# Graph attention, routed experts, relational convolution and a final expert layer

A Trainium2 kernel in Tile, and a series of changes to it. Each change is traced through the code, then its result is given.

The kernel normalises node rows, projects them into `H_tab`, and walks edge groups that gather rows, form attention terms and add one-hot matmul sums into the `ring` buffer. Between the groups, `fill` resumes four queues of generators: `take` drains ring blocks into `xr`, `route` picks one expert per node and scatters rows into `x_sort`, `experts` runs the small networks into `y_sort`, and `products` gathers those rows back and forms the products for `T_tab`. A step that yields `None` counts as waiting; any other value charges the budgets in `left`. Python order of the yields fixes the code order, the pools hand out slots, and generated semaphores order the engines. Afterwards the relational layer gathers `T_tab` into `acc` and a last expert layer writes `out`.

## The inputs

The reference program's inputs, by name, type and shape:

~~~text
x: float32 [6250, 256]
src: int32 [100000]
dst: int32 [100000]
edge_type_16: int32 [100000]
edge_weight1: float32 [100000, 1]
L0_gnn_W: float32 [256, 8, 32]
L0_gnn_att_src: float32 [8, 32]
L0_gnn_att_dst: float32 [8, 32]
L0_gnn_bias: float32 [256]
L0_ffn_router_w: float32 [32, 256]
L0_ffn_router_b: float32 [32]
L0_ffn_W1: float32 [32, 256, 64]
L0_ffn_b1: float32 [32, 64]
L0_ffn_W2: float32 [32, 64, 256]
L0_ffn_b2: float32 [32, 256]
L1_gnn_weight: float32 [16, 256, 256]
L1_ffn_Wr: float32 [256, 8]
L1_ffn_br: float32 [8]
L1_ffn_W1: float32 [8, 256, 512]
L1_ffn_b1: float32 [8, 512]
L1_ffn_W2: float32 [8, 512, 256]
L1_ffn_b2: float32 [8, 256]
L1_ffn_gamma: float32 [256]
L1_ffn_beta: float32 [256]
~~~

## The kernel

This version passes the check below. Parts that the changes do not touch are left out, as marked.

~~~python
import itertools
import math
from contextlib import ExitStack
import concourse.bass as bass
import concourse.tile as tile
from concourse import mybir
from concourse.bass import ds
from concourse.masks import make_identity
from concourse._compat import with_exitstack
F32 = mybir.dt.float32
I32 = mybir.dt.int32
AF = mybir.ActivationFunctionType
ALU = mybir.AluOpType
AX = mybir.AxisListType
DVE = mybir.EngineType.DVE
SP = mybir.EngineType.SP
ACT = mybir.EngineType.Activation
PSUM = bass.MemoryType.PSUM
DRAM = bass.MemoryType.DRAM
P = 128
D = 256
KC = D // P
HEADS = 8
HD = D // HEADS
NEG_SLOPE = 0.2
LN_EPS = 1e-5
T = 8
GE = P * T
Q = 4
QW = P // Q
QT = T // Q
SAFE_RANGE = 60.0
BIG = 1e30
E1 = 32
H1 = 64
NREL = 16
E2 = 8
F2 = 512
CAPACITY_FACTOR = 1.25
# ... lines 40 to 68 left out
):
    nc = tc.nc
    N = x.shape[0]
    NG = src.shape[0]
    NT = (N + P - 1) // P
    TAIL = N - (NT - 1) * P
    NB = NT + 1
    HA = D + HEADS
    HW = HA + HEADS
    RING = 16
    CHUNKS = [(0, 6), (6, 22), (22, NT)]
    blocks = [(t, min(4, NT - 1 - t), P) for t in range(0, NT - 1, 4)]
    blocks.append((NT - 1, 1, TAIL))
    def row_parts(r):
        return [(0, r)] if r % 16 == 0 else [(0, r - r % 16), (r - r % 16, r)]
    def row_bcast(ap, n):
        return bass.AP(tensor=ap.tensor, offset=ap.offset, ap=[[0, P], [1, n]])
    const = ctx.enter_context(tc.tile_pool(name="const", bufs=1))
    dram = ctx.enter_context(tc.tile_pool(name="dram", bufs=1, space=DRAM))
    def node_dma(eng, sb, dr, t0, n, r, store):
        for lo, hi in row_parts(r):
            if n == 1:
                d = dr[t0 * P + lo : t0 * P + hi, :]
                s = sb[lo:hi, 0, :]
            else:
                d = dr[t0 * P : (t0 + n) * P, :].rearrange("(j p) c -> p j c", p=P)
                s = sb[:, :n, :]
            eng.dma_start(d, s) if store else eng.dma_start(s, d)
    def steps_of(a, b, w):
        full = min(b, NT - 1)
        cuts = sorted({a, full, *range(-(-a // w) * w, full, w)})
        r = [(t, u - t, P) for t, u in zip(cuts, cuts[1:])]
        return r + [(NT - 1, 1, TAIL)] if b == NT else r
    ident = const.tile([P, P], F32, name="ident")
    make_identity(nc, ident)
    iota = const.tile([P, P], F32, name="iota")
    nc.gpsimd.iota(iota, pattern=[[1, P]], base=0, channel_multiplier=0,
                   allow_small_or_imprecise_dtypes=True)
    pcol = const.tile([P, 2], F32, name="pcol")
    nc.gpsimd.iota(pcol, pattern=[[P, 2]], base=0, channel_multiplier=1,
                   allow_small_or_imprecise_dtypes=True)
    ones = const.tile([P, P], F32, name="ones")
    nc.vector.memset(ones, 1.0)
    eps = const.tile([P, 1], F32, name="eps")
    nc.vector.memset(eps, LN_EPS)
    src_i = const.tile([P, T, NG], I32, name="src_i")
    idx1 = const.tile([P, T, NG], I32, name="idx1")
    ew_sb = const.tile([P, T, NG], F32, name="ew_sb")
    dst_f = const.tile([P, T, NG], F32, name="dst_f")
    rlm = const.tile([P, T, NG], F32, name="rlm")
    lob = const.tile([P, NG], F32, name="lob")
    qnode = const.tile([P, NG], F32, name="qnode")
    qrow = const.tile([P, NG], F32, name="qrow")
    qlo = const.tile([1, Q, NG], I32, name="qlo")
    win = const.tile([P, 3, NG], F32, name="win")
    meta = const.tile([1, 3, NG], I32, name="meta")
    flags = const.tile([1, 3], I32, name="flags")
    adsh = const.tile([P, NB, 2 * HEADS], F32, name="adsh")
    nc.vector.memset(adsh, 0.0)
    es_mt = ExitStack()
    mt = es_mt.enter_context(tc.tile_pool(name="mt", bufs=1)).tile([P, NB, HEADS], F32, name="mt")
    H_tab = dram.tile([N, HW], F32, name="H_tab")
    ad_tab = dram.tile([NB * P, 2 * HEADS], F32, name="ad_tab")
    T_tab = dram.tile([N, NREL, D], F32, name="T_tab")
    W2C = KC * H1
    B1C = W2C + D
    w_tab = dram.tile([E1, P, B1C + 4], F32, name="w_tab")
    x1_tab = dram.tile([N, 2 * D], F32, name="x1_tab")
    x2_tab = dram.tile([N, D], F32, name="x2_tab")
    class Chunk:
        def __init__(self, a, b, x_sort=None):
# ... lines 140 to 142 left out
            if x_sort is None:
                self.x_sort = dram.tile([self.xt * P, 2 * D], F32, name=f"x_sort{a}_{b}")
            self.y_sort = dram.tile([self.xt * P, D], F32, name=f"y_sort{a}_{b}")
# ... lines 146 to 149 left out
    def bcast_row(psum, sb, col, k, name):
        diag = sb.tile([k, k], F32, name=name + "_d")
        nc.vector.tensor_scalar(diag, ident[:k, :k], col, None, op0=ALU.mult)
        ps = psum.tile([P, k], F32, name=name + "_p")
        nc.tensor.matmul(ps, lhsT=ones[:k, :], rhs=diag, start=True, stop=True)
        return ps
    def window(pool, base, o, n):
        bi = pool.tile([P, n], I32, name="w_bi")
        nc.vector.tensor_copy(bi, base)
        lo = pool.tile([P, n], I32, name="w_lo")
        nc.vector.tensor_single_scalar(lo, bi, P - 1, op=ALU.bitwise_and)
        bk = pool.tile([P, n], I32, name="w_bk")
        nc.vector.tensor_single_scalar(bk, bi, 7, op=ALU.arith_shift_right)
        lof = pool.tile([P, n], F32, name="w_lof")
# ... lines 164 to 166 left out
        bf = pool.tile([P, n], F32, name="w_bf")
# ... lines 168 to 171 left out
    def window_rows(pool, d, di, o, base, n):
        dm = pool.tile([P, n * T], I32, name="w_dm")
        nc.vector.tensor_single_scalar(dm, di, P - 1, op=ALU.bitwise_and)
        off = pool.tile([P, n, T], F32, name="w_off")
# ... lines 176 to 183 left out
    with tc.tile_pool(name="prep", bufs=1) as prep, tc.tile_pool(name="prep_p", bufs=1, space=PSUM) as prep_p:
        nat = {}
        for name, a, dt in (("dst", dst, I32), ("src", src, I32), ("rel", rel, I32), ("ew", ew, F32)):
            nat[name] = prep.tile([NG, GE], dt, name="n_" + name)
            nc.sync.dma_start(nat[name], a.rearrange("g p t -> g (p t)"))
        dgf = prep.tile([NG, GE], F32, name="dgf")
        nc.vector.tensor_copy(dgf, nat["dst"])
        mm = prep.tile([NG, Q + 3], F32, name="mm")
        mx4 = prep.tile([NG, Q], F32, name="mx4")
        nc.vector.tensor_reduce(mx4, dgf.rearrange("g (q e) -> g q e", q=Q), AX.X, ALU.max)
        pad = prep.tile([NG, GE], F32, name="pad")
# ... lines 195 to 201 left out
        sp = prep.tile([NG, 2], F32, name="sp")
# ... lines 203 to 207 left out
        dq = prep.tile([NG, Q + 3, NG], F32, name="dq")
        for i in range(Q + 3):
            nc.vector.tensor_scalar(dq[:, i, :], ident[:NG, :NG], mm[:, i : i + 1], None, op0=ALU.mult)
        plo = prep_p.tile([P, Q + 1, NG], F32, name="plo")
        nc.tensor.matmul(plo, lhsT=ones[:NG, :], rhs=dq[:, : Q + 1, :], start=True, stop=True)
        phi = prep_p.tile([P, 2, NG], F32, name="phi")
        nc.tensor.matmul(phi, lhsT=ones[:NG, :], rhs=dq[:, Q + 1 :, :], start=True, stop=True)
        pqn = prep_p.tile([P, NG], F32, name="pqn")
        wide = prep.tile([NG, Q, QW], F32, name="wide")
        nc.vector.tensor_copy(wide, mm[:, :Q].rearrange("g (q o) -> g q o", o=1).to_broadcast([NG, Q, QW]))
        nc.tensor.matmul(pqn, lhsT=wide.rearrange("g q w -> g (q w)"), rhs=ident[:NG, :NG], start=True, stop=True)
        lo4 = prep.tile([P, Q, NG], F32, name="lo4")
# ... lines 220 to 222 left out
        ri = prep.tile([P, 2], I32, name="ri")
        nc.vector.tensor_copy(ri, pcol)
        nc.vector.tensor_single_scalar(ri, ri, QW - 1, op=ALU.bitwise_and)
        rf = prep.tile([P, 2], F32, name="rf")
        nc.vector.tensor_copy(rf, ri)
        nc.vector.tensor_scalar(qnode, pqn, rf[:, 0:1], None, op0=ALU.add)
        qi = prep.tile([P, NG], I32, name="qi")
# ... lines 230 to 232 left out
        df = prep.tile([1, NG], F32, name="df")
        nc.vector.tensor_tensor(df, phi[0:1, 0, :], lob[0:1, :], ALU.subtract)
        dfi = prep.tile([1, NG], I32, name="dfi")
        nc.vector.tensor_copy(dfi, df)
        nc.vector.tensor_single_scalar(meta[:, 2, :], dfi, 7, op=ALU.arith_shift_right)
        mx1 = prep.tile([1, 1], F32, name="mx1")
# ... lines 239 to 243 left out
        srf = prep.tile([NG, GE], F32, name="srf")
        nc.vector.tensor_copy(srf, nat["src"])
        i1f = prep.tile([NG, GE], F32, name="i1f")
        nc.vector.scalar_tensor_tensor(i1f, nat["src"], float(NREL), nat["rel"], op0=ALU.mult, op1=ALU.add)
        for a, o in ((dgf, dst_f), (srf, src_i), (i1f, idx1), (nat["ew"], ew_sb)):
            for h in range(2):
                w = T // 2
                pt = prep_p.tile([P, w, NG], F32, name="pt", bufs=2)
# ... lines 252 to 263 left out
    def ln_stats(pool, get, n, r, tag):
        mv = pool.tile([P, 4, 2], F32, name="mv" + tag)
        for j in range(n):
            st = pool.tile([P, 6], F32, name="st" + tag)
            nc.vector.bn_stats(st[:r, :], get(j))
            nc.vector.bn_aggr(mv[:r, j, :], st[:r, :])
        sd = pool.tile([P, 4], F32, name="sd" + tag)
        nc.scalar.activation(sd[:r, :n], mv[:r, :n, 1], AF.Sqrt, bias=eps[:r, :])
        rs = pool.tile([P, 4], F32, name="rs" + tag)
        nc.vector.reciprocal(rs[:r, :n], sd[:r, :n])
        return mv, rs
    def ln_block(pool, get, put, n, r, tag):
        mv, rs = ln_stats(pool, get, n, r, tag)
        for j in range(n):
            nc.vector.tensor_scalar(put(j), get(j), mv[:r, j, 0:1], rs[:r, j : j + 1],
                                    op0=ALU.subtract, op1=ALU.mult)
    def transpose_block(psum, pool, get, n, r, bufs):
        xT = pool.tile([P, KC, 4 * P], F32, name="xT", bufs=bufs)
        nn = (n - 1) * P + r
        for k in range(KC):
            pt = psum.tile([P, 4 * P], F32, name="pt")
# ... lines 285 to 291 left out
    with tc.tile_pool(name="ga", bufs=2) as pa, tc.tile_pool(name="ga1", bufs=1) as pa1, \
            tc.tile_pool(name="ga_p", bufs=2, space=PSUM) as pp:
        wa = pa1.tile([P, KC, D + 3 * HEADS], F32, name="wa")
        nc.sync.dma_start(wa[:, :, :D], gat_w.rearrange("(k p) h d -> p k (h d)", p=P))
        for i, a in enumerate((att_src, att_dst)):
            ab = pa1.tile([P, D], F32, name=f"ab{i}")
            nc.sync.dma_start(ab, row_bcast(a, D))
            for k in range(KC):
                wt = pa1.tile([P, D], F32, name="wt", bufs=2)
# ... lines 301 to 305 left out
        mx = pa1.tile([P, 2 * HEADS], F32, name="mx")
        nc.vector.memset(mx, -3e38)
        for t0, n, r in blocks:
            xin = pa.tile([P, 4, D], F32, name="xin", bufs=3)
            node_dma(nc.sync, xin, x, t0, n, r, False)
            x0 = pa.tile([P, 4, D], F32, name="x0")
            ln_block(pa, lambda j: xin[:r, j, :], lambda j: x0[:r, j, :], n, r, "a")
            xT = transpose_block(pp, pa, lambda j: x0[:r, j, :], n, r, 2)
            hb = pa.tile([P, 4, HW], F32, name="hb")
            for j in range(n):
                ph = pp.tile([P, D + 3 * HEADS], F32, name="ph")
# ... lines 317 to 325 left out
        pm = pp.tile([2 * HEADS, P], F32, name="pm", bufs=1)
        nc.tensor.transpose(pm, mx, ident)
        mc = pa1.tile([2 * HEADS, 1], F32, name="mc")
        nc.vector.tensor_reduce(mc, pm, AX.X, ALU.max)
        pb = bcast_row(pp, pa1, mc, 2 * HEADS, "amax")
        ar = pa1.tile([P, 2 * HEADS], F32, name="ar")
        nc.vector.tensor_copy(ar, pb)
        nc.vector.tensor_copy(mt, ar[:, None, :HEADS].to_broadcast([P, NB, HEADS]))
        rg = pa1.tile([1, HEADS], F32, name="rg")
        nc.vector.tensor_add(rg, ar[0:1, :HEADS], ar[0:1, HEADS:])
        rg1 = pa1.tile([1, 2], F32, name="rg1")
# ... lines 337 to 340 left out
    class Group:
        def __init__(self, pool, g, dynamic):
# ... lines 343 to 349 left out
            ii = pool.tile([P, 2, T], I32, name="d_ii")
            fw = pool.tile([P, 2, T], F32, name="d_fw")
            for o, a in ((ii[:, 0], src_i), (ii[:, 1], idx1), (fw[:, 0], dst_f), (fw[:, 1], ew_sb)):
                nc.vector.tensor_copy(o.rearrange("p (t o) -> p t o", o=1), a[:, :, ds(g, 1)])
            self.di = pool.tile([P, T], I32, name="d_di")
            nc.vector.tensor_copy(self.di, fw[:, 0, :])
            self.base = pool.tile([P, 1], F32, name="d_base")
# ... lines 357 to 360 left out
        def next_window(self):
            rl = self.pool.tile([P, 1, T], F32, name="d_rl")
            window_rows(self.pool, self.dst, self.di, rl, self.base, 1)
            self.rl = rl[:, 0, :]
            w = self.pool.tile([P, 3, 1], F32, name="d_win")
            self.bk = window(self.pool, self.base, w, 1)
            self.win = lambda i: w[:, i, :]
        def block(self, ring=False):
            b = self.bk[0:1, 0:1] if self.dynamic else meta[0:1, int(ring), self.g : self.g + 1]
            return nc.values_load(b, engines=(DVE,), min_val=0, max_val=RING - 1 if ring else NT - 1,
                                  skip_runtime_bounds_check_because="every window begins at or before a node")
        def gather(self, table, idx, width, name, bufs):
            hs = self.pool.tile([P, T, width], F32, name=name, bufs=bufs)
# ... lines 374 to 378 left out
        def onehot(self, weighted):
            n = P if self.dynamic else QW
            oh = self.pool.tile([P, T, n], F32, name="oh")
            column = lambda a: a.rearrange("p (t o) -> p t o", o=1).to_broadcast([P, T, n])
            nc.vector.tensor_tensor(oh, iota[:, None, :n].to_broadcast([P, T, n]), column(self.rl), ALU.is_equal)
            if weighted:
                nc.vector.tensor_tensor(oh, oh, column(self.w), ALU.mult)
            return oh
        def load_dst(self):
            n = GE if self.dynamic else QT * P
            self.db = self.pool.tile([P, n], I32, name="db", bufs=1 if self.dynamic else 2)
            if self.dynamic:
                nc.sync.dma_start(self.db, dst_rows[ds(self.g, 1), :].to_broadcast([P, GE]))
                return
            for q in range(Q):
                nc.scalar.dma_start(self.db[q * QW : (q + 1) * QW, :],
                                    bass.AP(tensor=dst.tensor, offset=dst.offset + self.g * GE + q * n,
                                            ap=[[0, QW], [1, n]]))
        def load_terms(self, aw):
            for q in range(Q):
                r = nc.values_load(qlo[0:1, q, self.g : self.g + 1], engines=(SP,), min_val=0, max_val=N - 1,
                                   skip_runtime_bounds_check_because="at most N - 1 by the minimum")
                nc.sync.dma_start(aw[q * QW : (q + 1) * QW, q, :], ad_tab[ds(r, QW), :])
            self.aw = aw
        def onehot_t(self):
            n = T if self.dynamic else QT
            oT = self.pool.tile([P, n, P], F32, name="oT")
# ... lines 406 to 409 left out
        def mult(self, psum, oh, vals, width):
            ps = psum.tile([P, 512], F32, name="agg")
            for t in range(T):
                nc.tensor.matmul(ps[:, :width], lhsT=oh[:, t, :], rhs=vals[:, t, :width], start=t == 0, stop=t == T - 1)
            return ps
        def quarters(self, psum, oh, vals, width):
            ps = psum.tile([P, 512], F32, name="qagg")
            for u in range(QT):
                for q in range(Q):
                    t = q * QT + u
                    nc.tensor.matmul(ps[q * QW : (q + 1) * QW, :width], lhsT=oh[:, t, :], rhs=vals[:, t, :width],
                                     start=u == 0, stop=u == QT - 1)
            return ps
        def leave(self, ps, width):
            qs = self.pool.tile([P, width], F32, name="qs")
            nc.scalar.copy(qs, ps[:, :width])
            pl = self.pool.tile([P, P], F32, name="pl")
            nc.vector.tensor_scalar(pl, iota, qrow[:, self.g : self.g + 1], None, op0=ALU.is_equal)
            return qs, pl
        def place(self, psum, parts, width):
            qs, pl = parts
            ps = psum.tile([P, 512], F32, name="agg")
            nc.tensor.matmul(ps[:, :width], lhsT=pl, rhs=qs, start=True, stop=True)
            return ps
        def add(self, ps, width, acc, ring=False):
            b = self.block(ring)
            for w in range(2):
                a = acc[:, ds(b + w, 1), :width].rearrange("p o c -> p (o c)")
                nc.vector.scalar_tensor_tensor(a, ps[:, :width], self.win(w), a, op0=ALU.mult, op1=ALU.add)
    def gat_rows(gr):
        return gr.gather(H_tab[:, :], gr.idx0, HW, "hs", 1 if gr.dynamic else 4)
    def gat_dest(gr):
        oT = gr.onehot_t()
        if not gr.dynamic:
            return oT, gr.aw
        b = gr.block()
        aw = gr.pool.tile([P, 2 * HEADS], F32, name="aw")
        nc.vector.tensor_scalar(aw, adsh[:, ds(b, 1), :].rearrange("p o c -> p (o c)"), gr.win(0), None, op0=ALU.mult)
        nc.vector.scalar_tensor_tensor(aw, adsh[:, ds(b + 1, 1), :].rearrange("p o c -> p (o c)"), gr.win(1), aw,
                                       op0=ALU.mult, op1=ALU.add)
        return oT, aw
    def gat_pick(gr, parts, psum):
        oT, aw = parts
        pq = psum.tile([P, 512], F32, name="pe")
        ex = pq[:, T * 2 * HEADS : T * 3 * HEADS].rearrange("p (t h) -> p t h", t=T)
        if gr.dynamic:
            pe = pq[:, : T * 2 * HEADS].rearrange("p (t h) -> p t h", t=T)
            for t in range(T):
                nc.tensor.matmul(pe[:, t, :], lhsT=oT[:, t, :], rhs=aw, start=True, stop=True)
            return pe, ex
        w = Q * 2 * HEADS
        for u in range(QT):
            nc.tensor.matmul(pq[:, u * w : (u + 1) * w], lhsT=oT[:, u, :], rhs=aw.rearrange("p q h -> p (q h)"),
                             start=True, stop=True)
        return pq[:, : QT * w].rearrange("p (u q h) -> p q u h", u=QT, q=Q), ex
    def gat_terms(gr, hs, dest):
        pe, ex = dest
        z = gr.pool.tile([P, T, 2 * HEADS], F32, name="z")
        split = (lambda a: a) if gr.dynamic else (lambda a: a.rearrange("p (q u) h -> p q u h", u=QT))
        nc.vector.tensor_tensor(split(z), split(hs[:, :, D:]), pe, ALU.add)
        dz = gr.pool.tile([P, T, HEADS], F32, name="dz")
        nc.vector.tensor_tensor(dz, z[:, :, :HEADS], z[:, :, HEADS:], ALU.max)
        if gr.dynamic or gr.g == NG - 1:
            nc.vector.tensor_scalar_min(dz, dz, 0.0)
        nc.scalar.activation(ex, dz, AF.Exp)
        nc.scalar.copy(hs[:, :, D:HA], ex)
    def gat_scale(hs, dest):
        hv = hs[:, :, :D].rearrange("p t (h d) -> p t h d", h=HEADS)
        pv = dest[1].rearrange("p t (h o) -> p t h o", o=1)
        nc.vector.tensor_tensor(hv, hv, pv.to_broadcast([P, T, HEADS, HD]), ALU.mult)
# ... lines 480 to 486 left out
    def rgcn_rows(gr):
        return gr.gather(T_tab.rearrange("n r o -> (n r) o"), gr.idx1, D, "ts", 1 if gr.dynamic else 4)
    def rgcn_whole(gr, psum, acc):
        hs = rgcn_rows(gr)
        gr.add(gr.mult(psum, gr.onehot(True), hs, D), D, acc)
# ... lines 492 to 501 left out
    def flag(i):
        return nc.values_load(flags[0:1, i : i + 1], min_val=0, max_val=NT,
                              skip_runtime_bounds_check_because="a flag")
    def own_max(gr, psum):
# ... lines 506 to 509 left out
        mk = gr.pool.tile([P, T * P], F32, name="mk")
        nc.vector.tensor_scalar(mk, oT.rearrange("p t e -> p (t e)"), 1.0, BIG, op0=ALU.subtract, op1=ALU.mult)
        m8 = gr.pool.tile([P, HEADS], F32, name="m8")
        for h in range(HEADS):
            pa = psum.tile([P, T * P], F32, name="pa")
# ... lines 515 to 517 left out
            tmp = gr.pool.tile([P, T * P], F32, name="tmp")
            nc.vector.tensor_tensor(tmp, pa, mk, ALU.add)
            nc.vector.tensor_reduce(m8[:, h : h + 1], tmp, AX.X, ALU.max)
        for w in range(2):
            off = gr.pool.tile([P, 1], F32, name="off")
            nc.vector.tensor_scalar(off, gr.win(w), 1.0, BIG, op0=ALU.subtract, op1=ALU.mult)
            mw = gr.pool.tile([P, HEADS], F32, name="mw")
# ... lines 525 to 527 left out
    with tc.If(flag(1) > 0):
        with tc.tile_pool(name="own", bufs=1) as po, tc.tile_pool(name="own_p", bufs=2, space=PSUM) as pp:
            nc.vector.memset(mt, -BIG)
            group_windows(po, lambda gr: own_max(gr, pp))
    with tc.tile_pool(name="sh", bufs=1) as ph:
        zt = ph.tile([P, NB, HEADS], F32, name="zt")
        nc.vector.tensor_tensor(zt, mt, adsh[:, :, :HEADS], ALU.add)
        sh = ph.tile([P, NB, HEADS], F32, name="sh")
# ... lines 536 to 541 left out
    class Flow:
        def __init__(self, es, bufs, psum_bufs):
            self.open, self.bufs = 0, 1
            self.ready = False
            enter = lambda name, **kw: es.enter_context(tc.tile_pool(name=name, **kw))
# ... lines 547 to 550 left out
            self.wr = self.c.tile([P, KC, NREL, D], F32, name="wr")
            self.gb = self.c.tile([P, D], F32, name="gb")
            self.rwT = self.c.tile([P, KC, E1], F32, name="rwT")
            self.rb = self.c.tile([P, E1], F32, name="rb")
            self.ecol = self.c.tile([P, E1], F32, name="ecol")
            self.before = self.c.tile([P, P], F32, name="before")
            self.hid = [self.c.tile([H1 + 1, 2, P], F32, name=f"hid{i}") for i in range(2)]
        def consts(self, zero):
            yield
            nc.vector.tensor_scalar(self.ecol, iota[:, :E1], float(-E1), None, op0=ALU.add)
            nc.vector.tensor_scalar(self.before, iota[:, :P], pcol[:, 0:1], None, op0=ALU.is_gt)
            for h in self.hid:
                nc.vector.memset(h[H1 : H1 + 1, :, :], 1.0)
            nc.sync.dma_start(self.gb, row_bcast(gat_bias, D))
            nc.sync.dma_start(self.rb, row_bcast(router_b, E1))
            rw = self.rt.tile([E1, D], F32, name="xs2", bufs=4)
            nc.sync.dma_start(rw, router_w)
            zr = self.rt.tile([P, 2 * D], F32, name="xs2", bufs=4)
            nc.vector.memset(zr, 0.0)
            pr = self.pb.tile([P, 512], F32, name="pb")
            for k in range(KC):
                nc.tensor.transpose(pr[:, k * E1 : (k + 1) * E1], rw[:, k * P : (k + 1) * P], ident[:E1, :E1])
            nc.vector.tensor_copy(self.rwT, pr[:, : KC * E1].rearrange("p (k e) -> p k e", k=KC))
            nc.sync.dma_start(w_tab.rearrange("e p w -> p e w"), zr[:, None, : B1C + 4].to_broadcast([P, E1, B1C + 4]))
            for k in range(KC):
                nc.sync.dma_start(w_tab[:, :, k * H1 : (k + 1) * H1], f1_w1[:, k * P : (k + 1) * P, :])
            nc.sync.dma_start(w_tab[:, :H1, W2C:B1C], f1_w2)
            nc.sync.dma_start(w_tab[:, H1, W2C:B1C], f1_b2)
            nc.sync.dma_start(w_tab[:, :H1, B1C], f1_b1)
            yield
            for c in range(zero.shape[0] // P):
                nc.sync.dma_start(zero[c * P : (c + 1) * P, :], zr)
                if c % 4 == 3:
                    yield
            self.ready = True
            for r in range(NREL):
                nc.sync.dma_start(self.wr[:, :, r, :], rel_w[r].rearrange("(k p) o -> p k o", p=P))
                if r % 2 == 1:
                    yield
        def norm(self, pool, get, put, n, r, tag, scalar):
            mv, rs = ln_stats(pool, get, n, r, tag)
            yield
            if scalar:
                nb = pool.tile([P, 4], F32, name="nb" + tag)
                nc.vector.scalar_tensor_tensor(nb[:r, :n], mv[:r, :n, 0], -1.0, rs[:r, :n], op0=ALU.mult, op1=ALU.mult)
            for j in range(n):
                if scalar:
                    nc.scalar.activation(put(j), get(j), AF.Identity, bias=nb[:r, j : j + 1], scale=rs[:r, j : j + 1])
                else:
                    nc.vector.tensor_scalar(put(j), get(j), mv[:r, j, 0:1], rs[:r, j : j + 1],
                                            op0=ALU.subtract, op1=ALU.mult)
        def take(self, ck, sums, ready):
            pool = self.rt
            for t0, n, r in steps_of(ck.a, ck.b, 4):
                while self.open == self.bufs:
                    yield None
                self.open += 1
                xr = pool.tile([P, 4, 2 * D], F32, name="xr", bufs=1)
                node_dma(nc.sync, xr[:, :, :D], x, t0, n, r, False)
                while not ready(t0 + n):
                    yield None
                blk = sums.block(t0, n, r)
                den = pool.tile([P, 4, HEADS], F32, name="den")
                nc.vector.tensor_scalar_max(den[:r, :n, :], blk[:, :, D:], 1e-36)
                nc.vector.reciprocal(den[:r, :n, :], den[:r, :n, :])
                o = xr[:r, :n, D:]
                for j in range(n):
                    nc.vector.tensor_tensor(
                        o[:, j, :].rearrange("p (h d) -> p h d", h=HEADS),
                        blk[:, j, :D].rearrange("p (h d) -> p h d", h=HEADS),
                        den[:r, j, :].rearrange("p (h o) -> p h o", o=1).to_broadcast([r, HEADS, HD]), ALU.mult)
                sums.clear(t0, n)
                nc.vector.tensor_tensor(o, o, self.gb[:r, None, :].to_broadcast([r, n, D]), ALU.add)
                nc.vector.scalar_tensor_tensor(xr[:r, :n, :D], o, 0.0, xr[:r, :n, :D], op0=ALU.max, op1=ALU.add)
                yield 0, 5.9
                for _ in self.norm(pool, lambda j: xr[:r, j, :D], lambda j: xr[:r, j, D:], n, r, "f", True):
                    yield 0, 2.6
                yield 0, 0.3
                node_dma(nc.sync, xr, x1_tab, t0, n, r, True)
                ck.taken.append(xr)
        def route(self, ck):
            pool, a = self.rt, ck.a
            nch = len(chunks)
            run = pool.tile([P, E1], F32, name="run", bufs=nch)
            nc.vector.memset(run, 0.0)
            me = pool.tile([P, ck.nt], F32, name="me", bufs=nch)
            nc.vector.memset(me, float(-E1))
            rsl = pool.tile([P, ck.nt], F32, name="rsl", bufs=nch)
            for i, (t0, n, r) in enumerate(steps_of(ck.a, ck.b, 4)):
                while len(ck.taken) <= i:
                    yield None
                xr = ck.taken[i]
                xT = pool.tile([P, KC, 4 * P], F32, name="xT", bufs=1)
                nn = (n - 1) * P + r
                for k in range(KC):
                    pt = self.pt.tile([P, 512], F32, name="pt") if k == 0 else self.pb.tile([P, 512], F32, name="pb")
# ... lines 647 to 649 left out
                self.open -= 1
                yield 1.6, 0
                pl = self.pb.tile([P, 512], F32, name="pb")
                for j in range(n):
# ... lines 654 to 656 left out
                lg = pool.tile([P, 4, E1], F32, name="lg")
                nc.vector.tensor_tensor(lg[:r, :n, :], pl[:r, : n * E1].rearrange("p (n e) -> p n e", n=n),
                                        self.rb[:r, None, :].to_broadcast([r, n, E1]), ALU.add)
                mxl = pool.tile([P, 4, 1], F32, name="mxl")
                nc.vector.tensor_reduce(mxl[:r, :n, :], lg[:r, :n, :], AX.X, ALU.max)
                eq = pool.tile([P, 4, E1], F32, name="eq", bufs=1)
# ... lines 663 to 668 left out
                oe = pool.tile([P, 4, E1], F32, name="oe", bufs=1)
                if r < P:
                    nc.vector.memset(oe, 0.0)
                nc.vector.tensor_tensor(oe[:r, :n, :], mer.to_broadcast([r, n, E1]), eb, ALU.is_equal)
                yield 2.0, 1.7
                pk = self.pb.tile([P, 512], F32, name="pb")
                w = n * E1
                nc.tensor.matmul(pk[:, :w], lhsT=self.before, rhs=oe[:, :n, :], start=True, stop=True)
                nc.tensor.matmul(pk[:, w : 2 * w], lhsT=ones, rhs=oe[:, :n, :], start=True, stop=True)
                rj = pool.tile([P, 4, E1], F32, name="rj", bufs=1)
                for j in range(n):
# ... lines 680 to 684 left out
                yield 0.6, 2.3
            def row(name, dt=F32):
                return pool.tile([P, E1], dt, name=name, bufs=1)
# ... lines 688 to 700 left out
            nc.vector.tensor_scalar(off, off, float(P), None, op0=ALU.mult)
            yield 0, 3.0
            slf = pool.tile([P, ck.nt], F32, name="slf", bufs=nch)
            for q0 in range(0, ck.nt, 4):
                n = min(4, ck.nt - q0)
                so = pool.tile([P, 4, E1], F32, name="lg")
# ... lines 707 to 712 left out
            ck.slot = pool.tile([P, ck.nt], I32, name="slot", bufs=nch)
# ... lines 714 to 716 left out
            cnt = pool.tile([P, 1], F32, name="cnt", bufs=1)
            nc.vector.tensor_reduce(cnt, le, AX.X, ALU.add)
            while not (ck.free() and self.ready):
                yield None
            def rows(j):
                r = P if a + j < NT - 1 else TAIL
                xs2 = pool.tile([P, 2 * D], F32, name="xs2", bufs=4)
                node_dma(nc.sync, xs2[:, None, :], x1_tab, a + j, 1, r, False)
                return r, xs2
            ahead = [rows(j) for j in range(min(3, ck.nt))]
            yield 0, 3.4
            pc = self.pb.tile([P, 512], F32, name="pb")
            nc.tensor.matmul(pc[0:1, :P], lhsT=cnt, rhs=ident, start=True, stop=True)
            ck.xe = pool.tile([1, ck.xt], I32, name="xe", bufs=nch)
            nc.vector.tensor_scalar_min(ck.xe, pc[0:1, : ck.xt], float(E1 - 1))
            for j in range(ck.nt):
                r, xs2 = ahead.pop(0)
                nc.gpsimd.indirect_dma_start(
                    out=ck.x_sort[:, :], out_offset=bass.IndirectOffsetOnAxis(ap=ck.slot[:r, j : j + 1], axis=0),
                    in_=xs2[:r, :], in_offset=None)
                if j + 3 < ck.nt:
                    ahead.append(rows(j + 3))
                if j % 8 == 7:
                    yield 0, 0.1
        def experts(self, ck):
            pool = self.ex
            xs_rows = ck.x_sort.rearrange("(c p) d -> p c d", p=P)
            ys_rows = ck.y_sort.rearrange("(c p) d -> p c d", p=P)
            pairs = [(c, min(2, ck.xt - c)) for c in range(0, ck.xt, 2)]
            live, late = {}, []
            np_ = len(pairs)
            for s in range(np_ + 5):
                if 4 <= s < np_ + 4:
                    lv = live.pop(s - 4)
                    c, n, hid = lv["c"], lv["n"], lv["hid"]
                    po = self.pb.tile([P, 512], F32, name="pb")
                    for j in range(n):
                        nc.tensor.matmul(po[:, j * D : (j + 1) * D], lhsT=hid[:, j, :], rhs=lv["w"][j][: H1 + 1, W2C:B1C], start=True, stop=True)
                    ys = pool.tile([P, 2, D], F32, name="ys", bufs=2)
                    nc.vector.scalar_tensor_tensor(ys[:, :n, :], po[:, : n * D].rearrange("p (n d) -> p n d", n=n), 0.0,
                                                   lv["xs"][:, :n, :D], op0=ALU.max, op1=ALU.add)
                    late.append((c, n, ys))
                if 3 <= s < np_ + 3:
                    lv = live[s - 3]
                    n, xT = lv["n"], lv["xT"]
                    ph = self.pb.tile([P, 512], F32, name="pb")
# ... lines 763 to 770 left out
                if 2 <= s < np_ + 2:
                    lv = live[s - 2]
                    c, n, xs = lv["c"], lv["n"], lv["xs"]
                    pt = self.pt.tile([P, 4 * P], F32, name="pt")
# ... lines 775 to 777 left out
                    xT = lv["xT"] = pool.tile([P, KC, 2 * P], F32, name="xTe")
                    nc.scalar.copy(xT[:, :, : n * P], pt.rearrange("p (k c) -> p k c", k=KC)[:, :, : n * P])
                if 2 <= s < np_ + 2:
                    lv = live[s - 2]
                    for j in range(lv["n"]):
                        w = pool.tile([P, B1C + 4], F32, name="w", bufs=6)
                        nc.sync.dma_start(w, w_tab[ds(lv["e"][j], 1)].rearrange("o p w -> (o p) w"))
                        lv["w"].append(w)
                if s < np_:
                    c, n = pairs[s]
                    lv = live[s] = {"c": c, "n": n, "e": [], "w": []}
                    xs = lv["xs"] = pool.tile([P, 2, 2 * D], F32, name="xs", bufs=5)
                    nc.sync.dma_start(xs[:, :n, :], xs_rows[:, c : c + n, :])
                    for j in range(n):
                        lv["e"].append(nc.values_load(
                            ck.xe[0:1, c + j : c + j + 1], engines=(SP,), min_val=0, max_val=E1 - 1,
                            skip_runtime_bounds_check_because="at most E1 - 1 by the minimum"))
                if len(late) > 1 or s == np_ + 4:
                    c, n, ys = late.pop(0)
                    nc.sync.dma_start(ys_rows[:, c : c + n, :], ys[:, :n, :])
                if s == np_ + 1:
                    ck.sorted = True
                yield 3.0, 0.8
            self.after(ck)
        def products(self, ck):
            pool = self.tp
            bl = steps_of(ck.a, ck.b, 2)
            live = {}
            def fetch(i):
                t0, n, r = bl[i]
                yg = pool.tile([P, 2, D], F32, name="yg", bufs=2)
                for j in range(n):
                    q = t0 - ck.a + j
                    nc.gpsimd.indirect_dma_start(
                        out=yg[:r, j, :], out_offset=None, in_=ck.y_sort[:, :],
                        in_offset=bass.IndirectOffsetOnAxis(ap=ck.slot[:r, q : q + 1], axis=0))
                node_dma(nc.sync, yg, x2_tab, t0, n, r, True)
                live[i] = [yg, None, None]
            def norm(i):
                t0, n, r = bl[i]
                yg = live[i][0]
                xl = pool.tile([P, 2, D], F32, name="xl2")
                live[i][1] = xl
                return self.norm(pool, lambda j: yg[:r, j, :], lambda j: xl[:r, j, :], n, r, "t", True)
            def transpose(i):
                t0, n, r = bl[i]
                xl = live[i][1]
                pt = self.pt.tile([P, 4 * P], F32, name="pt")
                xT = pool.tile([P, KC, 2 * P], F32, name="xTt")
                nn = (n - 1) * P + r
                for k in range(KC):
                    for j in range(n):
                        nc.tensor.transpose(pt[:, (k * 2 + j) * P : (k * 2 + j) * P + r], xl[:r, j, k * P : (k + 1) * P],
                                            ident[:r, :r])
                nc.scalar.copy(xT[:, :, :nn], pt.rearrange("p (k c) -> p k c", k=KC)[:, :, :nn])
                live[i][2] = xT
            yield None
            fetch(0)
            if len(bl) > 1:
                fetch(1)
            yield None
            for _ in norm(0):
                pass
            yield None
            transpose(0)
            for i, (t0, n, r) in enumerate(bl):
                xT = live[i][2]
                u = 0
                nm = None
                for j in range(n):
                    for h in range(NREL // 4):
                        for q in range(2):
                            tr = pool.tile([P, 2, D], F32, name="tr", bufs=3)
                            q0 = 4 * h + 2 * q
                            pr = self.pb.tile([P, 512], F32, name="pb")
# ... lines 853 to 856 left out
                            nc.scalar.copy(o2, pr[:r, :])
                            if u == 0 and i + 2 < len(bl):
                                fetch(i + 2)
                            if u in (2, 4) and i + 1 < len(bl):
                                nm = norm(i + 1) if nm is None else nm
                                next(nm, None)
                            if u == 6 and i + 1 < len(bl):
                                transpose(i + 1)
# ... lines 865 to 871 left out
        def __init__(self, tile_):
            self.t, self.drained = tile_, 0
        def block(self, t0, n, r):
            s0 = t0 % RING
            if s0 == 0 and t0:
                nc.vector.tensor_tensor(self.t[:, 0, :], self.t[:, 0, :], self.t[:, RING, :], ALU.add)
                nc.vector.memset(self.t[:, RING, :], 0.0)
            return self.t[:r, s0 : s0 + n, :]
        def clear(self, t0, n):
            nc.vector.memset(self.t[:, t0 % RING : t0 % RING + n, :], 0.0)
            self.drained = t0 + n
    class Sums:
        def __init__(self, tile_):
            self.t = tile_
        def block(self, t0, n, r):
            return self.t[:r, t0 : t0 + n, :]
        def clear(self, t0, n):
            pass
    drained = []
    with ExitStack() as es_flow:
        flow = Flow(es_flow, 2, 3)
        es = ExitStack()
        pg = es.enter_context(tc.tile_pool(name="ge", bufs=2))
        pr1 = es.enter_context(tc.tile_pool(name="ge1", bufs=1))
        pp = es.enter_context(tc.tile_pool(name="ge_p", bufs=2, space=PSUM))
        pi = es.enter_context(tc.tile_pool(name="ge_i", bufs=1, space=PSUM))
        aws = [pr1.tile([P, Q, 2 * HEADS], F32, name=f"aw{i}") for i in range(3)]
        for a in aws:
            nc.vector.memset(a, 0.0)
        ring = Ring(pr1.tile([P, RING + 1, HA], F32, name="ring"))
        nc.vector.memset(ring.t, 0.0)
        done = [-1]
        def ready(tiles):
            return done[0] >= min(NG - 1, tiles * P * NG // N + 1)
# ... lines 906 to 913 left out
        def step(kind):
            q = (takes, routes, runs, tails)[kind]
            while q:
                c = next(q[0], -1)
                if c == -1:
                    q.pop(0)
                    if kind == 1:
                        runs.append(flow.experts(chunks[len(chunks) - len(q) - 1]))
                    continue
                return c
            return None
        left = [0.0, 0.0]
        def fill(pe, dve, limits):
            left[:] = min(left[0], 0) + pe, min(left[1], 0) + dve
            any_ = False
            for kind, limit in enumerate(limits):
                for _ in range(limit):
                    if left[0] <= 0 or (kind < 3 and left[1] <= 0):
                        break
                    c = step(kind)
                    if c is None:
                        break
                    any_ = True
                    left[:] = left[0] - c[0], left[1] - c[1]
            return any_
        with tc.manual_schedule():
            boot = flow.consts(chunks[0].x_sort)
            groups = [Group(pg, g, False) for g in range(NG)]
            for g in range(2):
                groups[g].load_dst()
                groups[g].load_terms(aws[g % 3])
            dest = {0: gat_pick(groups[0], gat_dest(groups[0]), pp)}
            rows, hots, aggs, sums = {}, {}, {}, {}
            for g in range(NG + 3):
                if g < NG:
                    rows[g] = gat_rows(groups[g])
                if g >= 3:
                    drained.append(ring.drained)
                    groups[g - 3].add(sums.pop(g - 3), HA, ring.t, True)
                    done[0] = g - 3
                if 2 <= g < NG + 2:
                    parts = groups[g - 2].leave(aggs.pop(g - 2), HA)
                if g < NG:
                    hots[g] = groups[g].onehot(False)
                if g + 1 < NG:
                    oT = gat_dest(groups[g + 1])
                if g + 2 < NG:
                    groups[g + 2].load_dst()
                    groups[g + 2].load_terms(aws[(g + 2) % 3])
                next(boot, None)
                fill(6.5, 5.0, (1, 1, 2, 9))
                if 2 <= g < NG + 2:
                    sums[g - 2] = groups[g - 2].place(pi, parts, HA)
                if g + 1 < NG:
                    dest[g + 1] = gat_pick(groups[g + 1], oT, pp)
                if 0 < g <= NG:
                    gat_scale(rows[g - 1], dest[g - 1])
                    aggs[g - 1] = groups[g - 1].quarters(pi, hots.pop(g - 1), rows.pop(g - 1), HA)
                if g < NG:
                    gat_terms(groups[g], rows[g], dest[g])
        es.close()
        with tc.manual_schedule():
            while takes or routes or runs or tails:
                fill(4.0, 8.0, (1, 1, 1, 9))
    accp = ctx.enter_context(tc.tile_pool(name="acc", bufs=1))
    acc = accp.tile([P, NB, HA], F32, name="acc")
    with tc.tile_pool(name="fg", bufs=1) as fg:
        need = fg.tile([1, 2, NG], F32, name="need")
        g0 = 0
        for g in range(1, NG + 1):
            if g == NG or drained[g] != drained[g0]:
                nc.vector.memset(need[:, 0, g0:g], float(drained[g0] * P))
                nc.vector.memset(need[:, 1, g0:g], float((drained[g0] + RING - 1) * P))
                g0 = g
        nc.vector.tensor_tensor(need[:, 0, :], need[:, 0, :], lob[0:1, :], ALU.is_gt)
        nc.vector.tensor_tensor(need[:, 1, :], need[:, 1, :], lob[0:1, :], ALU.is_le)
        nc.vector.tensor_tensor(need[:, 0, :], need[:, 0, :], need[:, 1, :], ALU.max)
        bad = fg.tile([1, 2], F32, name="bad")
# ... lines 992 to 995 left out
    with tc.If(flag(2) > 0):
        with tc.tile_pool(name="gr", bufs=1) as pg, tc.tile_pool(name="gr_p", bufs=1, space=PSUM) as pp:
# ... lines 998 to 1010 left out
    def x2_rows():
        nc.vector.memset(acc[:, NT - 1 :, :], 0.0)
        for t0, n, r in blocks:
            node_dma(nc.sync, acc[:, t0 : t0 + n, :D], x2_tab, t0, n, r, False)
    x2_rows()
    with tc.tile_pool(name="re", bufs=2) as pg, tc.tile_pool(name="re_p", bufs=3, space=PSUM) as pp:
# ... lines 1017 to 1025 left out
    with tc.If(flag(0) > 0):
        with tc.tile_pool(name="rr", bufs=1) as pg, tc.tile_pool(name="rr_p", bufs=2, space=PSUM) as pp:
            x2_rows()
            group_windows(pg, lambda gr: rgcn_whole(gr, pp, acc))
    NFC = F2 // P
    with tc.tile_pool(name="f2c", bufs=1) as pc, tc.tile_pool(name="f2", bufs=2) as pf:
        xn = pc.tile([P, NT, D], F32, name="xn")
        wrt = pc.tile([P, KC, E2], F32, name="wrt")
        nc.sync.dma_start(wrt, f2_wr.rearrange("(k p) e -> p k e", p=P))
        br = pc.tile([P, E2], F32, name="br")
        nc.sync.dma_start(br, row_bcast(f2_br, E2))
        gm = pc.tile([P, D], F32, name="gm")
        nc.sync.dma_start(gm, row_bcast(gamma, D))
        bt = pc.tile([P, D], F32, name="bt")
        nc.sync.dma_start(bt, row_bcast(beta, D))
        we1 = pc.tile([P, 2, KC, F2], F32, name="we1")
        we2 = pc.tile([P, 2, NFC, D], F32, name="we2")
        be1 = pc.tile([P, 2, NFC], F32, name="be1")
        be2 = pc.tile([P, 2, D], F32, name="be2")
        cb = pc.tile([P, D], F32, name="cb")
        with tc.tile_pool(name="f2r_p", bufs=1, space=PSUM) as pp:
            psm = [pp.tile([P, 1], F32, name=f"psm{k}") for k in range(KC)]
# ... lines 1048 to 1053 left out
            mean = pc.tile([P, KC], F32, name="mean")
            for k in range(KC):
                nc.vector.tensor_scalar(mean[:, k : k + 1], psm[k], 1.0 / N, None, op0=ALU.mult)
            plg = pp.tile([P, E2], F32, name="plg")
# ... lines 1058 to 1061 left out
            def row(w=E2):
                return pc.tile([P, w], F32, name=f"s{next(small)}")
# ... lines 1064 to 1101 left out
            ix = pc.tile([P, 2, ni], I32, name="ix")
# ... lines 1103 to 1110 left out
            def fetch(o, table, i, c):
                nc.gpsimd.indirect_dma_start(
                    out=o, out_offset=None, in_=table,
                    in_offset=bass.IndirectOffsetOnAxis(ap=ix[:, i, c : c + 1], axis=0))
# ... lines 1115 to 1125 left out
        with tc.tile_pool(name="f2_t", bufs=2, space=PSUM) as pt, tc.tile_pool(name="f2_h", bufs=3, space=PSUM) as phd, \
                tc.tile_pool(name="f2_o", bufs=3, space=PSUM) as pot:
            for t0, n, r in blocks:
                nn = (n - 1) * P + r
                xT = transpose_block(pt, pf, lambda j: xn[:r, t0 + j, :], n, r, 2)
                hid = pf.tile([P, 2, NFC, 4 * P], F32, name="hid")
                for i in range(2):
                    for c in range(NFC):
                        ph = phd.tile([P, 512], F32, name="ph")
# ... lines 1135 to 1138 left out
                y = pf.tile([P, 4, D], F32, name="y")
                for j in range(n):
                    po = pot.tile([P, D], F32, name="po")
# ... lines 1142 to 1150 left out
                ot = pf.tile([P, 4, D], F32, name="ot")
                nc.gpsimd.tensor_tensor(ot[:r, :n, :], y[:r, :n, :], acc[:r, t0 : t0 + n, :D], ALU.add)
                node_dma(nc.sync, ot, out, t0, n, r, True)
_EDGES = ("src", "dst", "edge_type_16", "edge_weight1")
_INS = ["x", "src", "dst", "edge_type_16", "edge_weight1", "L0_gnn_W", "L0_gnn_att_src", "L0_gnn_att_dst",
# ... lines 1156 to 1158 left out
def kernel(**inputs):
# ... lines 1160 to 1164 left out
    for name in _INS:
# ... lines 1166 to 1171 left out
        args.append(nc.dram_tensor(f"in_{name}_dram", a.shape, mybir.dt.from_np(a.dtype), kind="ExternalInput").ap())
    shape = inputs["x"].shape
    args.append(nc.dram_tensor("out_0_dram", shape, F32, kind="ExternalOutput").ap())
# ... lines 1175 to 1179 left out
~~~

## The check

Each version is built for the chip and then run in the instruction-level simulator with its race detector on. The run must end, and the outputs must be finite and agree with the reference within bounds. A version can fail by a data race (a PSUM bank conflict among them), a semaphore race, a deadlock, NaN or inf, wrong values, a read of memory that it has not written, or a refusal by the build. The simulator fills memory that was never written with NaN and refuses most reads of bytes that still belong to an earlier tile. Tile gives a tile its slot at its first write; tiles of one tag take their slots in the order in which the code first writes them, while other ready work may be reordered; a deadlock over slots is found when the kernel is built.

## Change 1, to the kernel above

This one passes the check and is taken as given; a later change starts from it.

~~~diff
--- before.py
+++ after.py
@@ -620,14 +620,15 @@
                         blk[:, j, :D].rearrange("p (h d) -> p h d", h=HEADS),
                         den[:r, j, :].rearrange("p (h o) -> p h o", o=1).to_broadcast([r, HEADS, HD]), ALU.mult)
                 sums.clear(t0, n)
+                yield 0, 3.5
                 nc.vector.tensor_tensor(o, o, self.gb[:r, None, :].to_broadcast([r, n, D]), ALU.add)
                 nc.vector.scalar_tensor_tensor(xr[:r, :n, :D], o, 0.0, xr[:r, :n, :D], op0=ALU.max, op1=ALU.add)
-                yield 0, 5.9
+                yield 0, 2.4
                 for _ in self.norm(pool, lambda j: xr[:r, j, :D], lambda j: xr[:r, j, D:], n, r, "f", True):
                     yield 0, 2.6
-                yield 0, 0.3
                 node_dma(nc.sync, xr, x1_tab, t0, n, r, True)
                 ck.taken.append(xr)
+                yield 0, 0.3
         def route(self, ck):
             pool, a = self.rt, ck.a
             nch = len(chunks)
@@ -647,7 +648,6 @@
                     for j in range(n):
                         nc.tensor.transpose(pt[:, j * P : j * P + r], xr[:r, j, D + k * P : D + (k + 1) * P], ident[:r, :r])
                     nc.scalar.copy(xT[:, k, :nn], pt[:, :nn])
-                self.open -= 1
                 yield 1.6, 0
                 pl = self.pb.tile([P, 512], F32, name="pb")
                 for j in range(n):
@@ -682,6 +682,7 @@
                 nc.vector.tensor_tensor(rj[:, :n, :], rj[:, :n, :], oe[:, :n, :], ALU.mult)
                 nc.vector.tensor_reduce(rsl[:, t0 - a : t0 - a + n].rearrange("p (n o) -> p n o", o=1), rj[:, :n, :],
                                         AX.X, ALU.add)
+                self.open -= 1
                 yield 0.6, 2.3
             def row(name, dt=F32):
                 return pool.tile([P, E1], dt, name=name, bufs=1)
@@ -736,26 +737,26 @@
                     in_=xs2[:r, :], in_offset=None)
                 if j + 3 < ck.nt:
                     ahead.append(rows(j + 3))
-                if j % 8 == 7:
+                if j % 4 == 3:
                     yield 0, 0.1
         def experts(self, ck):
             pool = self.ex
             xs_rows = ck.x_sort.rearrange("(c p) d -> p c d", p=P)
             ys_rows = ck.y_sort.rearrange("(c p) d -> p c d", p=P)
             pairs = [(c, min(2, ck.xt - c)) for c in range(0, ck.xt, 2)]
-            live, late = {}, []
+            live = {}
             np_ = len(pairs)
-            for s in range(np_ + 5):
-                if 4 <= s < np_ + 4:
+            for s in range(np_ + 4):
+                if s >= 4:
                     lv = live.pop(s - 4)
                     c, n, hid = lv["c"], lv["n"], lv["hid"]
                     po = self.pb.tile([P, 512], F32, name="pb")
                     for j in range(n):
                         nc.tensor.matmul(po[:, j * D : (j + 1) * D], lhsT=hid[:, j, :], rhs=lv["w"][j][: H1 + 1, W2C:B1C], start=True, stop=True)
-                    ys = pool.tile([P, 2, D], F32, name="ys", bufs=2)
+                    ys = pool.tile([P, 2, D], F32, name="ys")
                     nc.vector.scalar_tensor_tensor(ys[:, :n, :], po[:, : n * D].rearrange("p (n d) -> p n d", n=n), 0.0,
                                                    lv["xs"][:, :n, :D], op0=ALU.max, op1=ALU.add)
-                    late.append((c, n, ys))
+                    nc.sync.dma_start(ys_rows[:, c : c + n, :], ys[:, :n, :])
                 if 3 <= s < np_ + 3:
                     lv = live[s - 3]
                     n, xT = lv["n"], lv["xT"]
@@ -792,9 +793,6 @@
                         lv["e"].append(nc.values_load(
                             ck.xe[0:1, c + j : c + j + 1], engines=(SP,), min_val=0, max_val=E1 - 1,
                             skip_runtime_bounds_check_because="at most E1 - 1 by the minimum"))
-                if len(late) > 1 or s == np_ + 4:
-                    c, n, ys = late.pop(0)
-                    nc.sync.dma_start(ys_rows[:, c : c + n, :], ys[:, :n, :])
                 if s == np_ + 1:
                     ck.sorted = True
                 yield 3.0, 0.8
@@ -831,7 +829,6 @@
                                             ident[:r, :r])
                 nc.scalar.copy(xT[:, :, :nn], pt.rearrange("p (k c) -> p k c", k=KC)[:, :, :nn])
                 live[i][2] = xT
-            yield None
             fetch(0)
             if len(bl) > 1:
                 fetch(1)
~~~

## Change 2, on top of change 1

This one passes the check and is taken as given; some later changes start from it.

~~~diff
--- before.py
+++ after.py
@@ -832,11 +832,12 @@
             fetch(0)
             if len(bl) > 1:
                 fetch(1)
-            yield None
+            yield 0, 0
+            yield 0, 0
             for _ in norm(0):
-                pass
-            yield None
+                yield 0, 1.2
             transpose(0)
+            yield 0.6, 0
             for i, (t0, n, r) in enumerate(bl):
                 xT = live[i][2]
                 u = 0
@@ -933,45 +934,43 @@
                     any_ = True
                     left[:] = left[0] - c[0], left[1] - c[1]
             return any_
-        with tc.manual_schedule():
-            boot = flow.consts(chunks[0].x_sort)
-            groups = [Group(pg, g, False) for g in range(NG)]
-            for g in range(2):
-                groups[g].load_dst()
-                groups[g].load_terms(aws[g % 3])
-            dest = {0: gat_pick(groups[0], gat_dest(groups[0]), pp)}
-            rows, hots, aggs, sums = {}, {}, {}, {}
-            for g in range(NG + 3):
-                if g < NG:
-                    rows[g] = gat_rows(groups[g])
-                if g >= 3:
-                    drained.append(ring.drained)
-                    groups[g - 3].add(sums.pop(g - 3), HA, ring.t, True)
-                    done[0] = g - 3
-                if 2 <= g < NG + 2:
-                    parts = groups[g - 2].leave(aggs.pop(g - 2), HA)
-                if g < NG:
-                    hots[g] = groups[g].onehot(False)
-                if g + 1 < NG:
-                    oT = gat_dest(groups[g + 1])
-                if g + 2 < NG:
-                    groups[g + 2].load_dst()
-                    groups[g + 2].load_terms(aws[(g + 2) % 3])
-                next(boot, None)
-                fill(6.5, 5.0, (1, 1, 2, 9))
-                if 2 <= g < NG + 2:
-                    sums[g - 2] = groups[g - 2].place(pi, parts, HA)
-                if g + 1 < NG:
-                    dest[g + 1] = gat_pick(groups[g + 1], oT, pp)
-                if 0 < g <= NG:
-                    gat_scale(rows[g - 1], dest[g - 1])
-                    aggs[g - 1] = groups[g - 1].quarters(pi, hots.pop(g - 1), rows.pop(g - 1), HA)
-                if g < NG:
-                    gat_terms(groups[g], rows[g], dest[g])
+        boot = flow.consts(chunks[0].x_sort)
+        groups = [Group(pg, g, False) for g in range(NG)]
+        for g in range(2):
+            groups[g].load_dst()
+            groups[g].load_terms(aws[g % 3])
+        dest = {0: gat_pick(groups[0], gat_dest(groups[0]), pp)}
+        rows, hots, aggs, sums = {}, {}, {}, {}
+        for g in range(NG + 3):
+            if g < NG:
+                rows[g] = gat_rows(groups[g])
+            if g >= 3:
+                drained.append(ring.drained)
+                groups[g - 3].add(sums.pop(g - 3), HA, ring.t, True)
+                done[0] = g - 3
+            if 2 <= g < NG + 2:
+                parts = groups[g - 2].leave(aggs.pop(g - 2), HA)
+            if g < NG:
+                hots[g] = groups[g].onehot(False)
+            if g + 1 < NG:
+                oT = gat_dest(groups[g + 1])
+            if g + 2 < NG:
+                groups[g + 2].load_dst()
+                groups[g + 2].load_terms(aws[(g + 2) % 3])
+            next(boot, None)
+            fill(6.5, 5.0, (1, 1, 2, 9))
+            if 2 <= g < NG + 2:
+                sums[g - 2] = groups[g - 2].place(pi, parts, HA)
+            if g + 1 < NG:
+                dest[g + 1] = gat_pick(groups[g + 1], oT, pp)
+            if 0 < g <= NG:
+                gat_scale(rows[g - 1], dest[g - 1])
+                aggs[g - 1] = groups[g - 1].quarters(pi, hots.pop(g - 1), rows.pop(g - 1), HA)
+            if g < NG:
+                gat_terms(groups[g], rows[g], dest[g])
         es.close()
-        with tc.manual_schedule():
-            while takes or routes or runs or tails:
-                fill(4.0, 8.0, (1, 1, 1, 9))
+        while fill(4.0, 8.0, (1, 1, 1, 9)):
+            pass
     accp = ctx.enter_context(tc.tile_pool(name="acc", bufs=1))
     acc = accp.tile([P, NB, HA], F32, name="acc")
     with tc.tile_pool(name="fg", bufs=1) as fg:
~~~

## Change 3, to the kernel above

~~~diff
--- before.py
+++ after.py
@@ -973,8 +973,8 @@
                     gat_terms(groups[g], rows[g], dest[g])
         es.close()
         with tc.manual_schedule():
-            while takes or routes or runs or tails:
-                fill(4.0, 8.0, (1, 1, 1, 9))
+            while fill(4.0, 8.0, (1, 1, 1, 9)):
+                pass
     accp = ctx.enter_context(tc.tile_pool(name="acc", bufs=1))
     acc = accp.tile([P, NB, HA], F32, name="acc")
     with tc.tile_pool(name="fg", bufs=1) as fg:
~~~

The change makes the final drain loop stop when a call of `fill` returns false, where it stopped when the four queues were empty. Two things are to be checked: whether every call of `fill` advances some generator by a step that is not `None` while work remains, and whether every row of `x2_tab` has been written before `x2_rows` loads it.

`step` returns `None` for an empty queue and for a generator that yields `None`, and `fill` then leaves that kind without setting `any_`. `products` begins with three such yields: before `fetch(0)`, behind the first two fetches, and behind `norm(0)`. The last chunk's `products` gathers what its `experts` stored, so `takes`, `routes` and `runs` are empty by then. A call that counts no other step returns false at the first `None`. If one still counts steps of an earlier `products` before it, the next call emits `fetch(0)` and `fetch(1)`, meets the second `None`, and returns false. The loop ends with `tails` not empty.

Of the last chunk no more than its first two steps, at most four tiles, reach `x2_tab`; `fetch(i + 2)` is never reached. Neither are `transpose(0)` and the `tr` loop, so no `T_tab` row of a node from tile 22 on is written. `rgcn_rows` gathers by `idx1`, which is `src` times 16 plus `rel`, and so moves NaN for those sources. `x2_rows` copies the unwritten rows of `x2_tab` into `acc` too, and `add` combines that with sums of gathered rows.

Verdict: it produces NaN or inf.

Result: the version produced NaN or inf.

~~~text
NonfiniteError: T_tab_93 has 15360 nan elements, 46.875% of the runs that the gather moves
~~~

## Change 4, on top of change 2

~~~diff
--- before.py
+++ after.py
@@ -620,15 +620,14 @@
                         blk[:, j, :D].rearrange("p (h d) -> p h d", h=HEADS),
                         den[:r, j, :].rearrange("p (h o) -> p h o", o=1).to_broadcast([r, HEADS, HD]), ALU.mult)
                 sums.clear(t0, n)
-                yield 0, 3.5
                 nc.vector.tensor_tensor(o, o, self.gb[:r, None, :].to_broadcast([r, n, D]), ALU.add)
                 nc.vector.scalar_tensor_tensor(xr[:r, :n, :D], o, 0.0, xr[:r, :n, :D], op0=ALU.max, op1=ALU.add)
-                yield 0, 2.4
+                yield 0, 5.9
                 for _ in self.norm(pool, lambda j: xr[:r, j, :D], lambda j: xr[:r, j, D:], n, r, "f", True):
                     yield 0, 2.6
+                yield 0, 0.3
                 node_dma(nc.sync, xr, x1_tab, t0, n, r, True)
                 ck.taken.append(xr)
-                yield 0, 0.3
         def route(self, ck):
             pool, a = self.rt, ck.a
             nch = len(chunks)
~~~

The change merges two yields of `take` into one and puts the last yield back in front of the `x1_tab` store and the append to `ck.taken`. Two things are to be checked: whether the final loop over `fill` still advances some queue on each call until all are empty, and whether `route` reads an `xr` only after `norm` has written it and before its slot is reused.

The resume behind `yield 0, 0.3` now stores to `x1_tab`, appends to `ck.taken`, and runs on to `while self.open == self.bufs`. With `self.open` at 1 and `bufs` at 1 that resume returns `None`, and so does an emptied `takes`. Nothing is charged, so `left` is still positive when the same call tries `routes`. The front `route`, if it waited for this block, finds it and yields `1.6, 0`; if an earlier chunk's `route` waits before its scatter instead, `experts` yields `3.0, 0.8`. Either sets `any_`. The merged charge of 5.9 is below the 8.0 added per call, and the start of `products` yields only tuples. The loop goes on while work remains.

`append` follows the exhausted `norm` loop, whose activations write `xr[:r, j, D:]`. The transposes in `route` read exactly those columns, after the append. `self.open -= 1` stands behind the reduction into `rsl`, so the next `xr` is created after the old tile's last reader in the code. The single slot passes on only once all accessors of the old tile are done.

Verdict: it passes the check.

Result: the version passed the check.

## Change 5, on top of change 2

~~~diff
--- before.py
+++ after.py
@@ -648,6 +648,7 @@
                     for j in range(n):
                         nc.tensor.transpose(pt[:, j * P : j * P + r], xr[:r, j, D + k * P : D + (k + 1) * P], ident[:r, :r])
                     nc.scalar.copy(xT[:, k, :nn], pt[:, :nn])
+                self.open -= 1
                 yield 1.6, 0
                 pl = self.pb.tile([P, 512], F32, name="pb")
                 for j in range(n):
~~~

The change adds a decrement of `self.open` in `route` after the transposes, while the decrement after the reduction into `rsl` stays. Two things are to be checked: whether `self.open` equals the number of `xr` tiles still in use each time `take` compares it with `self.bufs`, and whether each `xr` is read by its transposes before a later `xr` is first written to the same slot.

Each block adds 1 to `self.open` in `take` and now subtracts 2 in `route`. After the first block the count can stand at 0 with one `xr` open, and it falls by one more per block. `take` stops only at 1, so it may trace several loads before `route` reaches the first of those tiles. The counter no longer equals the tiles in use; it decides only how early a load is traced.

The tag `xr` has one slot, which passes on when all accessors of its tile are done, including transposes traced later. The next load waits for them. They wait for the activations of their own `take` step and for slots of `pt` and `pb`, and the copies behind them for a slot of `xT`. `take` creates none of these three; its tiles are `xr`, `den` and the statistics tagged `f`. Earlier holders belong to `consts`, to the routing of earlier blocks and chunks, or to expert and product steps on earlier chunks, whose `x1_tab` rows are disjoint. None needs the waiting `xr`. Without a manual schedule the transposes are ready work and may go first, so no circle closes and no tile is overwritten early.

Verdict: it passes the check.

Result: the version passed the check.

## Change 6, to the kernel above

~~~diff
--- before.py
+++ after.py
@@ -831,7 +831,6 @@
                                             ident[:r, :r])
                 nc.scalar.copy(xT[:, :, :nn], pt.rearrange("p (k c) -> p k c", k=KC)[:, :, :nn])
                 live[i][2] = xT
-            yield None
             fetch(0)
             if len(bl) > 1:
                 fetch(1)
~~~

The change removes the empty yield in front of `fetch(0)` in `products`, so the first gathers are emitted at that generator's first step. Two things are to be checked: whether all stores of `ys` into `y_sort` precede the gathers that read those rows, and whether the gathers, at their earlier place in the manual schedule, wait only on work that can finish without them.

`late` gains one entry per step for s = 4 to np_ + 3, np_ entries in all. The pop runs when `len(late) > 1`, first at s = 5, and once more when `s == np_ + 4`: np_ - 1 pops and a last one. Every pair's `ys` is therefore stored inside the loop, and `self.after(ck)` comes behind it. The gathers of `fetch(0)` and `fetch(1)` depend on those stores through `ck.y_sort`. The Trainium skill's DMA page says a dependent DMA must wait for the earlier one's completion semaphore; the tracked dependency supplies that wait.

The gathers need three things: the stores, `ck.slot` from `route`, and two `yg` slots with `bufs=2`. `step` resumes only `tails[0]`, so an earlier chunk's `products` has ended and traced all its `yg` readers. All three lie earlier in the code. The `x2_tab` store behind each gather waits for that gather, which is also earlier. Dropping one uncharged `None` thus moves the gathers without turning a wait forward.

Verdict: it passes the check.

Result: the version passed the check.
